# A change to a kernel

A Trainium2 kernel in raw Bass. Each change is traced through the code before it is run; then its result is given, and at the end why.

## The inputs

The reference program's inputs, by name, type and shape:

~~~text
x: float32 [10000, 512]
src: int32 [15000]
dst: int32 [15000]
L0_gnn_W_l: float32 [512, 512]
L0_gnn_W_r: float32 [512, 512]
L0_gnn_att: float32 [8, 64]
L0_gnn_bias: float32 [512]
L0_ffn_Wr: float32 [512, 8]
L0_ffn_br: float32 [8]
L0_ffn_W1: float32 [8, 512, 32]
L0_ffn_b1: float32 [8, 32]
L0_ffn_W2: float32 [8, 32, 512]
L0_ffn_b2: float32 [8, 512]
L1_gnn_W: float32 [512, 512]
L1_gnn_b: float32 [512]
L1_ffn_hash_proj: float32 [4, 512, 64]
L1_ffn_W1: float32 [64, 512, 32]
L1_ffn_W2: float32 [64, 32, 512]
~~~

## The kernel

This version passes the check below. Parts that the changes do not touch are left out, as marked.

~~~python
import numpy as np
from contextlib import ExitStack
import concourse.bass as bass
from concourse import mybir
from concourse.alu_op_type import AluOpType as ALU
ACT = mybir.ActivationFunctionType
F32 = mybir.dt.float32
BF16 = mybir.dt.bfloat16
I32 = mybir.dt.int32
U32 = mybir.dt.uint32
AX = mybir.AxisListType
P = 128
N, D = 10000, 512
E = 15000
H, C = 8, 64
DK = D // P
NT = -(-N // P)
NP = NT * P
TAIL = N - (NT - 1) * P
CE = C + 1
XE = H * CE
AW = XE + H
EP, EC = 120, E // 120
ET = -(-E // P)
EQ = -(-ET // 4)
FL = EP * P
NONE = ET * P
NE, FH = 8, 32
FC = NE * FH
ME, MH, MF = 64, 4, 32
MC = ME * MF
CAP = 4 * N * 2 // ME
SLOTS = -(-CAP // P)
WR = 6
LISTED = (2 * N + ME * (P - 1)) // P
# ... lines 36 to 51 left out
def gnn_ffn(nc, x, xTt, src, dst, Wl, Wr, att, gbias, Wc0, b1c, W2e, b2e, WT, bG, hashp, M1, M2, out):
    ctx = ExitStack()
    with ctx:
        def sb(name, shape, dt=F32, on=None):
            return (on or ctx).enter_context(nc.sbuf_tensor(name, shape, dt))
        phase = []
        def sem(name):
            phase.append(nc.alloc_semaphore(name=name))
            return phase[-1]
# ... lines 61 to 65 left out
        def sems(name, n):
            return [sem(f"{name}{i}") for i in range(n)]
        psum = ctx.enter_context(nc.psum_tensor("psum", [P, 8, 512], F32))
        bank = [psum[:, i, :] for i in range(8)]
        pair = [psum[:, 4 + 2 * i:6 + 2 * i, 0:XE // 2] for i in range(2)]
# ... lines 71 to 73 left out
        EO = nc.dram_tensor("edge_sums0", [NONE + 16, AW], F32).ap()
        X2 = nc.dram_tensor("x2_rows", [NP, D], F32).ap()
        GR = nc.dram_tensor("gcn_rows", [NP, D], F32).ap()
        EO2 = nc.dram_tensor("edge_sums1", [NONE + 16, D], F32).ap()
# ... lines 78 to 80 left out
        ident = sb("ident", [P, P])
# ... lines 82 to 84 left out
        mhalf = sb("mhalf", [P, NT])
# ... lines 86 to 88 left out
        wc = sb("wc", [P, DK, FC + NE])
# ... lines 90 to 98 left out
        deg1 = sb("deg1", [P, NT])
        dis = sb("dis", [P, NT])
# ... lines 101 to 103 left out
        ones = sb("ones", [P, P])
        attc = sb("attc", [P, DK])
        attw = sb("attw", [P, 2, DK, 4 * H])
        mk = sb("mk", [P, P])
        mkn = sb("mkn", [P, P])
        mrow = sb("mrow", [P, 2], I32)
# ... lines 110 to 125 left out
        def heads(a, w=C):
            return a.rearrange("p (h c) -> p h c", h=H)[:, :, 0:w]
# ... lines 128 to 204 left out
        with nc.Block() as block:
            @block.sync
            def _(sp):
                def load(t):
                    s, n = t % 4, TAIL if t == NT - 1 else P
                    if t >= 4:
                        sp.wait_ge(a_mm, t - 3)
                    sp.dma_start(xT[:, s, :, :].rearrange("p k n -> p (k n)"), row(xTt, t)).then_inc(a_lt[s], 16)
                    if t >= 4:
                        sp.wait_ge(a_bn, t - 3)
                        sp.wait_ge(a_xb, t - 3)
                    sp.dma_start(xa[0:n, s, :], row(x, t, n)).then_inc(a_ld[s], 16)
                def store(t):
                    s = t % 4
                    sp.wait_ge(a_xl, t + 1)
                    sp.dma_start(row(XL, t), xl[:, s, :]).then_inc(a_st[s], 16)
                    sp.wait_ge(a_xr, t + 1)
                    sp.dma_start(row(XR, t), xr[:, s, :]).then_inc(a_sr[s], 16)
                    sp.wait_ge(a_xb, t + 1)
                    sp.dma_start(row(XX, t), xb[:, s, :]).then_inc(a_sb[s], 16)
                tiles_in_turn(NT, ((0, load), (4, store)))
                sp.wait_ge(w_rest, 9 * 16)
                sp.wait_ge(c_st, 48)
                for s in range(4):
                    sp.wait_ge(a_st[s], 16 * len(range(s, NT, 4)))
                    sp.wait_ge(a_sr[s], 16 * len(range(s, NT, 4)))
                    sp.wait_ge(a_sb[s], 16 * len(range(s, NT, 4)))
# ... lines 232 to 282 left out
            def _(pool):
# ... lines 284 to 317 left out
                def root(t):
# ... lines 319 to 325 left out
                    pool.tensor_tensor(rs[:, s, :], ve[:, s, :], mhalf[:, 0:1], ALU.pow).then_inc(a_rs, 1)
# ... lines 327 to 331 left out
                    pool.tensor_tensor(xsc[:, s, 0:1], minus1[:], nm[:, s, :], ALU.subtract)
                    pool.tensor_tensor(xsc[:, s, 1:2], rs[:, s, :], one[:], ALU.add).then_inc(a_sc, 1)
                def att_mul(t):
# ... lines 335 to 338 left out
                    if t >= 2:
# ... lines 340 to 351 stand in the diff
                nc.vector.tensor_copy(ef[:], ei[:]).then_inc(c_ef, 1)
# ... lines 353 to 356 left out
                def centre(w, b, n):
                    dve.wait_ge(a_cs, n)
                    nc.vector.scalar_tensor_tensor(w[:], bank[b].unsqueeze(1).to_broadcast([P, DK, D]), -1.0 / D, w[:],
# ... lines 360 to 487 left out
            def _(pe):
# ... lines 489 to 518 left out
                def tables(t):
                    if t == 7:
                        pe.wait_ge(c_dg, 1)
                        nc.tensor.matmul(bank[1][:, 0:EP], ones[0:EP, :], dgf[:], start=True, stop=True).then_inc(c_dgm, 1)
                        for a, rows in enumerate((win[:, 1, 0:P], win[:, 0, 0:P])):
                            last = nc.tensor.transpose(bank[6][:, a * EP:(a + 1) * EP], rows, ident[0:EP, 0:EP])
# ... lines 525 to 536 left out
        ml = sb("ml", [P, AW])
        mg = sb("mg", [P, AW])
# ... lines 539 to 544 left out
        mT = sb("mT", [P, 8, DK, P], F32, pb)
        mR = sb("mR", [P, 8, DK, P], F32, pb)
        pf = sb("pf", [P, 2, P], F32, pb)
        mx = sb("mx", [P, 2, P], F32, pb)
# ... lines 549 to 551 left out
        vv = sb("vv", [P, 8, XE], F32, pb)
# ... lines 553 to 559 stand in the diff
            return range(4 * u, min(4 * u + 4, ET)) if 0 <= u < EQ else ()
# ... lines 561 to 566 stand in the diff
                        sp.wait_ge(b_S, u - 1)
                    sp.dma_start(md[:, h, :, :].rearrange("p j c -> p (j c)"),
                                 FD[4 * u * P:4 * (u + 1) * P].partition_broadcast(P)).then_inc(b_md[h], 16)
                    if u >= 2:
                        sp.wait_ge(b_mx, u - 1)
                    sp.dma_start(rst[:, h, :], bass.AP(RRR.tensor, 4 * u * 2 * P, [[2 * P, 4], [0, P // 4], [1, 2 * P]]))\
                        .then_inc(b_rs[h], 16)
                def store(u):
# ... lines 575 to 589 stand in the diff
                    if w >= 16:
                        pool.wait_ge(b_v, w - 15)
                    pool.indirect_dma_start(gl[:, w % 16, :], None, XL, bass.IndirectOffsetOnAxis(idx[:, 0, w:w + 1], 0),
                                            bounds_check=NP - 1, oob_is_err=False).then_inc(b_gl[w % 16], 16)
                    if w >= 8:
                        pool.wait_ge(b_m, w - 7)
                    pool.indirect_dma_start(gr[:, w % 8, :], None, XR, bass.IndirectOffsetOnAxis(idx[:, 1, w:w + 1], 0),
                                            bounds_check=NP - 1, oob_is_err=False).then_inc(b_gr[w % 8], 16)
            @block.vector
            def _(dve):
                nc.vector.memset(ml[:], 0.0).then_inc(b_0, 1)
                nc.vector.memset(mg[:], 0.0).then_inc(b_0, 1)
# ... lines 602 to 626 left out
                def same_run(u):
                    h = u % 2
                    dve.wait_ge(b_md[h], 16 * (u // 2 + 1))
                    if u >= 2:
                        dve.wait_ge(b_s, 4 * (u - 1))
                    nc.vector.tensor_tensor(sm[:, h, :, :], md[:, h, :, :],
                                            kd[:, 4 * u:4 * u + 4].unsqueeze(2).to_broadcast([P, 4, P]),
                                            ALU.is_equal).then_inc(b_S, 1)
                def weigh(w):
                    u, j = w // 4, w % 4
                    dve.wait_ge(b_wt, u + 1)
                    if w >= 8:
                        dve.wait_ge(b_s, w - 7)
                    nc.vector.tensor_tensor(heads(vv[:, w % 8, :], CE)[:, :, 0:C], heads(gl[:, w % 16, :]),
                                            wt[:, u % 2, j, :].unsqueeze(2).to_broadcast([P, H, C]),
                                            ALU.mult).then_inc(b_v, 1)
                for u in range(EQ + 2):
                    ws, mid, old = quad(u), u - 1 if 1 <= u <= EQ else None, quad(u - 2)
                    for k in range(4):
                        for w in ws[k:k + 1]:
                            both(w)
                        if k == 1 and mid is not None:
# ... lines 649 to 651 left out
                        for w in old[k:k + 1]:
                            weigh(w)
                        if k == 0 and mid is not None:
# ... lines 655 to 661 stand in the diff
                    pe.wait_ge(b_m, w + 1)
                    if w >= 2:
                        pe.wait_ge(b_mT, w - 1)
                    tr4(bank[w % 2], me[:, w % 4, :]).then_inc(b_t, 1)
                def logits(u):
                    pe.wait_ge(b_mT, quad(u)[-1] + 1)
                    if u >= 2:
                        pe.wait_ge(b_mo, u - 1)
                    for a, rows in enumerate((mT, mR)):
                        for k in range(DK):
                            for w in quad(u):
                                j = w % 4
                                last = nc.tensor.matmul(bank[2 + u % 2][32 * j:32 * j + 32, 0:P], attw[:, a, k, :],
# ... lines 675 to 677 left out
                def weights(u):
# ... lines 679 to 681 left out
                    nc.tensor.transpose(bank[2 + h][:, 2 * P:3 * P], mx[:, h, :], ident[:]).then_inc(b_et, 1)
                def sums(w):
                    u, j = w // 4, w % 4
                    pe.wait_ge(b_S, u + 1)
                    pe.wait_ge(b_v, w + 1)
                    pe.wait_ge(b_wo, u + 1)
                    if w >= 2:
                        pe.wait_ge(b_r, w - 1)
                    for a in range(2):
                        last = nc.tensor.matmul(pair[w % 2][:, a, :], sm[:, u % 2, j, :],
                                                vv[:, w % 8, a * XE // 2:(a + 1) * XE // 2], start=True, stop=True)
                    last.then_inc(b_s, 1)
                for u in range(EQ + 2):
                    ws, mid, old = quad(u), u - 1 if 1 <= u <= EQ else None, quad(u - 2)
                    if mid is not None:
                        logits(mid)
                    for k in range(4):
                        for w in ws[k:k + 1]:
                            turn(w)
                        if k == 3 and mid is not None:
                            weights(mid)
                        for w in old[k:k + 1]:
                            sums(w)
            @block.scalar
            def _(act):
                def turned(w):
                    act.wait_ge(b_t, w + 1)
                    if w >= 8:
                        act.wait_ge(b_at, w // 4 - 1)
                    act.activation(mR[:, w % 8, :, :].rearrange("p k n -> p (k n)"), bank[w % 2], ACT.Relu)
                    act.activation(mT[:, w % 8, :, :].rearrange("p k n -> p (k n)"), bank[w % 2], ACT.Copy)\
                        .then_inc(b_mT, 1)
                def expo(u):
                    h = u % 2
                    act.wait_ge(b_d, u + 1)
                    if u >= 2:
                        act.wait_ge(b_et, u - 1)
                    act.activation(ea[:, h, :], dd[:, h, :], ACT.Exp).then_inc(b_e, 1)
                def of_heads(a):
                    return a.rearrange("p (j m) -> p j m", j=4)[:, :, 0:H]
                def largest(u):
                    h = u % 2
                    act.wait_ge(b_et, u + 1)
                    if u >= 2:
                        act.wait_ge(b_v, 4 * (u - 1))
                    act.activation(wt[:, h, :, :], of_heads(bank[2 + h][:, P:2 * P]), ACT.Copy).then_inc(b_wt, 1)
                    if u >= 2:
                        act.wait_ge(b_s, 4 * (u - 1))
                    act.activation(vv[:, 4 * h:4 * h + 4, :].rearrange("p j (h c) -> p j h c", h=H)[:, :, :, C],
# ... lines 731 to 736 stand in the diff
                    act.wait_ge(b_s, w + 1)
                    act.activation(eo[:, u % 2, j, 0:XE].rearrange("p (a c) -> p a c", a=2), pair[w % 2], ACT.Copy)\
                        .then_inc(b_r, 1)
                for u in range(EQ + 2):
                    ws, mid, old = quad(u), u - 1 if 1 <= u <= EQ else None, quad(u - 2)
                    for k in range(4):
                        for w in ws[k:k + 1]:
# ... lines 744 to 746 left out
                        for w in old[k:k + 1]:
# ... lines 748 to 847 stand in the diff
        li = sb("li", [P, 4, D], F32, pc)
        mxn = sb("mxn", [P, 4, H], F32, pc)
        df = sb("df", [P, 2, 4, H], F32, pc)
        fe = sb("fe", [P, 2, 2, 4, H], F32, pc)
        rd = sb("rd", [P, 4, H], F32, pc)
# ... lines 853 to 863 left out
        hb = sb("hb", [P, 2, FC + NE], F32, pc)
# ... lines 865 to 867 left out
        hm = sb("hm", [P, 2, FC + P], F32, pc)
        hT = sb("hT", [P, 2, FC // P, P], F32, pc)
        hTb = sb("hTb", [P, 2, P], BF16, pc)
# ... lines 871 to 876 stand in the diff
         c_tr1, c_x1T, c_up, c_hb, c_m8, c_i8, c_ix, c_oh, c_hm, c_trh, c_hT, c_dn, c_x2, c_nm2, c_sq2, c_ve2, c_rs2,
         c_sc, c_gs, c_b2) = (
            sem("c_" + n) for n in ("mn df f s den rd w ta ts o ex xq x1 nm sq ve rs tr1 x1T up hb m8 i8 ix oh hm "
                                    "trh hT dn x2 nm2 sq2 ve2 rs2 sc gs b2").split())
# ... lines 881 to 897 left out
        with nc.Block() as block:
            @block.sync
            def _(sp):
                def load(t):
                    s = t % 4
                    if t >= 4:
                        sp.wait_ge(c_xq, t - 3)
                    sp.dma_start(xx[:, s, :], row(XX, t)).then_inc(c_ld[s], 16)
                    if t >= 4:
                        sp.wait_ge(c_ts, t - 3)
                    sp.dma_start(li[:, s, :], row(XL, t)).then_inc(c_ll[s], 16)
                def store_x2(t):
                    sp.wait_ge(c_x2, t + 1)
                    sp.dma_start(row(X2, t), x2[:, t % 12, :]).then_inc(c_sx[t % 12], 16)
                def store_g(t):
                    sp.wait_ge(c_gs, t + 1)
                    sp.dma_start(row(GR, t), gs[:, t % 6, :]).then_inc(c_sg[t % 6], 16)
                tiles_in_turn(NT, ((0, load), (16, store_x2), (26, store_g)))
                for s in range(12):
                    sp.wait_ge(c_sx[s], 16 * len(range(s, NT, 12)))
                for s in range(6):
                    sp.wait_ge(c_sg[s], 16 * len(range(s, NT, 6)))
            @block.gpsimd
            def _(pool):
# ... lines 922 to 948 left out
                def minus_mean2(b):
                    n = slice(0, last4(b) - 4 * b)
# ... lines 951 to 955 left out
                def root2(b):
                    n = slice(0, last4(b) - 4 * b)
# ... lines 958 to 960 left out
                    pool.wait_ge(c_ve2, b + 1)
# ... lines 962 to 967 stand in the diff
                    if t + 9 < NT:
                        edge_rows(t + 9)
                tiles_in_turn(NT, ((3, average), (9, pairwise(root1)), (6, pairwise(minus_mean1)), (15, fourwise(minus_mean2)),
                                    (20, fourwise(root2)), (1, later_rows)))
            @block.vector
            def _(dve):
                nc.vector.tensor_copy(b2p[:], b2[:]).then_inc(c_b2, 1)
                dve.wait_ge(c_b2, 1)
# ... lines 976 to 986 stand in the diff
                    return slice(4 * b, last4(b)), slice(0, last4(b) - 4 * b)
                def larger(b):
                    own, n = group(b)
# ... lines 990 to 993 left out
                    nc.vector.tensor_tensor(mxn[:, n, :], ai[:, ring4(b), XE:AW][:, n, :], selfa[:, own, :], ALU.max)\
                        .then_inc(c_mn, 1)
                def below(b):
                    own, n = group(b)
# ... lines 998 to 1004 left out
                def edge_share(b):
                    own, n = group(b)
# ... lines 1007 to 1009 left out
                def weight_sum(b):
                    own, n = group(b)
# ... lines 1012 to 1103 left out
                def slopes(b):
                    own, n = slice(4 * b, last4(b)), slice(0, last4(b) - 4 * b)
# ... lines 1106 to 1114 left out
                def shifts_up(b):
                    own, n = slice(4 * b, last4(b)), slice(0, last4(b) - 4 * b)
                    dve.wait_ge(c_sc, 3 * b + 2)
                    nc.vector.tensor_tensor(sB[:, b % 5, 6, n], sB[:, b % 5, 6, n], dis[:, own], ALU.add).then_inc(c_sc, 1)
                tiles_in_turn(NT, (
                    (11, hidden), (5, negative), (0, once(larger, 0)), (21, fourwise(slopes)), (11, best), (2, listed_part),
                    (0, once(below, 0)), (21, fourwise(shifts)), (11, its_number), (2, self_part),
                    (0, once(edge_share, 1)), (21, fourwise(shifts_up)), (11, number_f), (4, positive),
                    (0, once(weight_sum, 1)), (11, one_hot), (0, once(inverse, 1)), (14, add_experts), (11, routed),
# ... lines 1124 to 1130 stand in the diff
                        pe.wait_ge(c_x1T, t - 1)
                    tr4(bank[4 * (t % 2)], x1[:, t % 10, :]).then_inc(c_tr1, 1)
                def up(t):
# ... lines 1134 to 1136 left out
                    mm4(bank[1 + 4 * (t % 2)][:, 0:FC + NE], x1T[:, t % 2, :, :], wc).then_inc(c_up, 1)
                def turn_h(t):
# ... lines 1139 to 1142 left out
                    tr4(bank[2 + 4 * h], hm[:, h, :], FC // P + 1).then_inc(c_trh, 1)
                def down(t):
# ... lines 1145 to 1148 left out
                    for k in range(FC // P):
                        nc.tensor.matmul(bank[3 + 4 * h], hT[:, h, k, :], w2[:, k, :], start=(k == 0), stop=False)
                    nc.tensor.matmul(bank[3 + 4 * h], hTb[:, h, :], b2p[:], start=False, stop=True).then_inc(c_dn, 1)
# ... lines 1152 to 1157 stand in the diff
                    if b >= 2:
                        act.wait_ge(c_ts, 4 * (b - 1))
                        act.wait_ge(c_ta, 4 * (b - 1))
                    act.activation(fe[:, b % 2, :, n, :], df[:, :, n, :], ACT.Exp).then_inc(c_f, 1)
# ... lines 1162 to 1164 left out
                def exp_of(t):
# ... lines 1166 to 1168 left out
                    act.activation(mi[:, t % 2, :], oc[:, t % 3, :], ACT.Exp).then_inc(c_ex, 1)
# ... lines 1170 to 1198 left out
                def scaled(t):
# ... lines 1200 to 1202 left out
                    act.activation(gs[:, t % 6, :], x2[:, t % 12, :], ACT.Identity, scale=sum2(t, 5),
# ... lines 1204 to 1207 left out
        pd = ExitStack()
        nl = sb("nl", [P, D])
        ng = sb("ng", [P, D])
# ... lines 1211 to 1217 stand in the diff
            @block.sync
            def _(sp):
# ... lines 1220 to 1231 stand in the diff
                    if w >= 8:
                        pool.wait_ge(d_s, w - 7)
                    pool.indirect_dma_start(gg[:, w % 8, :], None, GR, bass.IndirectOffsetOnAxis(idx[:, 0, w:w + 1], 0),
                                            bounds_check=NP - 1, oob_is_err=False).then_inc(d_ld[w % 8], 16)
            @block.vector
            def _(dve):
                nc.vector.memset(nl[:], 0.0).then_inc(d_0, 1)
                nc.vector.memset(ng[:], 0.0).then_inc(d_0, 1)
                for u in range(EQ):
                    if u == 4:
                        dve.wait_ge(d_hs, 1)
                        nc.vector.scalar_tensor_tensor(hp[:], bank[7][:, 0:MH * ME].unsqueeze(1).to_broadcast([P, DK, MH * ME]),
                                                       -1.0 / D, hp[:], ALU.mult, ALU.add).then_inc(d_wc, 1)
                    if u == 6:
                        dve.wait_ge(d_ws, 1)
                        nc.vector.scalar_tensor_tensor(wg[:], bank[6].unsqueeze(1).to_broadcast([P, DK, D]), -1.0 / D, wg[:],
                                                       ALU.mult, ALU.add).then_inc(d_wc, 1)
                    dve.wait_ge(d_md, u + 1)
                    if u >= 2:
                        dve.wait_ge(d_s, 4 * (u - 1))
# ... lines 1252 to 1258 stand in the diff
                def heads_of(u):
                    if u >= 2:
                        pe.wait_ge(d_S, u - 1)
                    for j in range(4):
                        w = 4 * u + j
                        last = nc.tensor.matmul(bank[4 + u % 2][:, j * P:(j + 1) * P],
                                                ident[0:EP, w:w + 1].to_broadcast([EP, P]), win[:, 0, 0:P],
                                                start=True, stop=True)
                    last.then_inc(d_md, 1)
                heads_of(0)
                for w in range(ET):
# ... lines 1270 to 1276 left out
                    if w == 8:
                        for k in range(DK):
                            last = nc.tensor.matmul(bank[7][:, 0:MH * ME], ones[:], hp[:, k, :], start=(k == 0),
                                                    stop=(k == DK - 1))
                        last.then_inc(d_hs, 1)
                    if w == 14:
                        for k in range(DK):
                            last = nc.tensor.matmul(bank[6], ones[:], wg[:, k, :], start=(k == 0), stop=(k == DK - 1))
                        last.then_inc(d_ws, 1)
# ... lines 1286 to 1288 left out
            def _(act):
                for w in range(ET):
# ... lines 1291 to 1322 stand in the diff
        IDX = nc.dram_tensor("slot_tokens", [(ME * SLOTS + LISTED), P], I32).ap()
# ... lines 1324 to 1367 left out
        cc = sb("cc", [P, ME], F32, pe_)
# ... lines 1369 to 1374 left out
        tab = sb("tab", [P, 4], F32, pe_)
# ... lines 1376 to 1381 stand in the diff
            sems("e_" + n, k) for n, k in (("ld", 4), ("lx", 8), ("le", 8), ("s3", 8), ("sn", 4), ("id", 1)))
        (e_co, e_lo, e_0, e_y, e_try, e_yT, e_g, e_z, e_r, e_x3, e_nm, e_sq, e_ve, e_rs, e_n3, e_tr, e_nT, e_lg, e_lc, e_m8, e_i8,
         e_cd, e_ab, e_ti, e_at, e_rk, e_pk, e_sl, e_oh, e_vm, e_os, e_cu, e_pre, e_jk, e_pl, e_tw, e_p2, e_k1,
         e_k2, e_w, e_i, e_is, e_sk, e_tot, e_w1) = (
            sem("e_" + n) for n in ("co lo 0 y try yT g z r x3 nm sq ve rs n3 tr nT lg lc m8 i8 cd ab ti at rk pk sl oh vm os "
                                    "cu pre jk pl tw p2 k1 k2 w i is sk tot w1").split())
# ... lines 1388 to 1403 left out
        with nc.Block() as block:
# ... lines 1405 to 1439 left out
            def _(pool):
# ... lines 1441 to 1451 left out
                def edge_rows(t):
# ... lines 1453 to 1455 left out
                    pool.indirect_dma_start(ea2[:, t % 8, :], None, EO2, bass.IndirectOffsetOnAxis(nodeq[:, t:t + 1], 0),
                                            bounds_check=NONE, oob_is_err=False).then_inc(e_le[t % 8], 16)
                def enter(t):
                    pool.wait_ge(e_w, t // 4 + 1)
                    pool.wait_ge(e_is, 16)
                    for k in range(2):
                        pool.indirect_dma_start(IDXF, bass.IndirectOffsetOnAxis(sl3[:, k, t:t + 1], 0),
                                                sl3[:, 2, t:t + 1], None, bounds_check=ME * SLOTS * P - 1,
                                                oob_is_err=False).then_inc(e_id[0], 16)
# ... lines 1465 to 1470 left out
                def root(t):
# ... lines 1472 to 1476 left out
                        pool.wait_ge(e_n3, t - 3)
# ... lines 1478 to 1483 stand in the diff
                pool.memset(idr[:], 0).then_inc(e_lo, 1)
# ... lines 1485 to 1492 left out
                for c in range(2):
                    pool.indirect_dma_start(idr[:, c, :], None, IDX, bass.IndirectOffsetOnAxis(tid[:, c:c + 1], 0),
                                            bounds_check=ME * SLOTS + LISTED - 1, oob_is_err=False)\
                        .then_inc(g_ld, 16)
# ... lines 1497 to 1502 stand in the diff
                def both(t):
# ... lines 1504 to 1679 left out
                for c in range(2):
# ... lines 1681 to 1685 left out
                    then(nc.vector.tensor_tensor(tt[:, c, 2:3], ntl[:, c:c + 1], tt[:, c, 1:2], ALU.subtract))
# ... lines 1687 to 1695 left out
                nc.vector.tensor_copy(ids[:], bank[1][:, 0:2 * P]).then_inc(g_rw, 1)
# ... lines 1697 to 1702 stand in the diff
                        pe.wait_ge(e_yT, t)
# ... lines 1704 to 1821 left out
            def _(sp):
                sp.wait_ge(z_0, 1)
                sp.dma_start(YL[LISTED * P:LISTED * P + P, :], zrow[:]).then_inc(z_st, 16)
                for g in range(EARLY, NG):
                    if g >= WR:
                        sp.wait_ge(p_dn, tiles(g - WR)[-1] + 1)
                    for t in tiles(g):
                        down_weights(sp, t)
            @block.gpsimd
            def _(pool):
                pool.memset(zrow[:], 0.0).then_inc(z_0, 1)
                for t in range(LISTED):
                    if t < 8:
                        pool.wait_ge(p_clear, t + 1)
                    if t >= 8:
                        pool.wait_ge(p_tr, t - 7)
                    pool.indirect_dma_start(xg[:, t % 8, :], None, XN3, bass.IndirectOffsetOnAxis(ids[:, t:t + 1], 0),
                                            bounds_check=NP - 1, oob_is_err=False).then_inc(p_ld[t % 8], 16)
# ... lines 1840 to 1971 left out
            def _(sp):
                def load(b):
                    if b >= 3:
                        sp.wait_ge(q_st[b % 3], 16 * (b // 3))
                    n = len(members(b))
                    sp.dma_start(qx[:, b % 3, 0:n, :], X3[4 * b * P:(4 * b + n) * P, :].rearrange("(t p) c -> p t c", p=P))\
                        .then_inc(q_x[b % 3], 16)
                def store(b):
                    sp.wait_ge(q_b, members(b)[-1] + 1)
                    n = sum(1 for t in members(b) if t < NT - 1)
                    if n < len(members(b)):
                        sp.dma_start(out[(NT - 1) * P:N, :], qx[0:TAIL, b % 3, n, :]).then_inc(q_st[b % 3], 16)
                    sp.dma_start(out[4 * b * P:(4 * b + n) * P, :].rearrange("(t p) c -> p t c", p=P),
                                 qx[:, b % 3, 0:n, :]).then_inc(q_st[b % 3], 16)
                for b in range(NG4 + 1):
                    if b < NG4:
                        load(b)
                    if b >= 1:
                        store(b - 1)
                for k in range(3):
                    sp.wait_ge(q_st[k], 16 * (len(range(k, NG4, 3)) + ((NG4 - 1) % 3 == k)))
            @block.gpsimd
            def _(pool):
                for b in range(NG4):
                    if b >= 3:
                        pool.wait_ge(q_ix, b - 2)
                        pool.wait_ge(q_b, members(b - 3)[-1] + 1)
                    for t in members(b):
                        for k in range(2):
                            pool.indirect_dma_start(q0[:, b % 3, t % 4, k, :], None, YL,
                                                    bass.IndirectOffsetOnAxis(qs[:, b % 3, t % 4, k:k + 1], 0),
                                                    bounds_check=LISTED * P, oob_is_err=False)\
                                .then_inc(q_ld[b % 3], 16)
# ... lines 2005 to 2075 left out
~~~

## The check

Each version is built for the chip and then run in the instruction-level simulator with its race detector on. The run must end, and the outputs must be finite and agree with the reference within bounds. A version can fail by a data race, a semaphore race, a deadlock, NaN or inf, wrong values, a read of memory that it has not written, or a refusal by the build. The simulator fills memory that was never written with NaN and refuses most reads of bytes that still belong to an earlier tile.

## Change 1, to the kernel above

~~~diff
--- before.py
+++ after.py
@@ -340,12 +340,13 @@
                         pool.wait_ge(a_al, t - 1)
                     pool.tensor_tensor(la[:, h, :], mm[:, h, :], att_b[:], ALU.mult).then_inc(a_la, 1)
                 def degrees(t):
-                    if t == NT - 1:
+                    if t >= NT - 5:
+                        piece = slice(16 * (t - NT + 5), min(16 * (t - NT + 6), NT))
                         pool.wait_ge(h_deg, 2)
-                        pool.tensor_tensor(dis[:], deg1[:], mhalf[:], ALU.pow).then_inc(a_dis, 1)
+                        pool.tensor_tensor(dis[:, piece], deg1[:, piece], mhalf[:, piece], ALU.pow).then_inc(a_dis, 1)
                 tiles_in_turn(NT, ((0, root), (3, att_mul), (0, degrees)))
                 pool.wait_ge(a_sc, NT)
-                pool.wait_ge(a_dis, 1)
+                pool.wait_ge(a_dis, 5)
             @block.vector
             def _(dve):
                 dve.wait_ge(c_int, 32)
@@ -553,7 +554,7 @@
         wt = sb("wt", [P, 2, 4, H], F32, pb)
         eo = sb("eo", [P, 2, 4, AW], F32, pb)
         b_gl, b_gr = sems("b_gl", 16), sems("b_gr", 8)
-        b_md, b_rs, b_st = sems("b_md", 2), sems("b_rs", 2), sems("b_st", 2)
+        b_md, b_rs, b_st, b_bd = sems("b_md", 2), sems("b_rs", 2), sems("b_st", 2), sems("b_bd", 2)
         (b_m, b_t, b_mT, b_at, b_pf, b_mx, b_d, b_e, b_et, b_wt, b_wo, b_mo, b_S, b_v, b_s, b_r, b_0) = (
             sem("b_" + n) for n in "m t mT at pf mx d e et wt wo mo S v s r 0".split())
         def quad(u):
@@ -561,6 +562,7 @@
         with nc.Block() as block:
             @block.sync
             def _(sp):
+                sp.wait_ge(b_0, 2)
                 def tables(u):
                     h = u % 2
                     if u >= 2:
@@ -575,15 +577,21 @@
                     ws = quad(u)
                     sp.wait_ge(b_r, ws[-1] + 1)
                     sp.wait_ge(b_mo, u + 1)
+                    for w in ws:
+                        sp.dma_start(ml[w:w + 1, :], eo[P - 1:P, u % 2, w % 4, :]).then_inc(b_bd[u % 2], 16)
+                        sp.dma_start(mg[w:w + 1, :], eo[0:1, u % 2, w % 4, :]).then_inc(b_bd[u % 2], 16)
                     sp.dma_start(EO[ws[0] * P:(ws[-1] + 1) * P, :].rearrange("(j p) c -> p j c", p=P),
                                  eo[:, u % 2, 0:len(ws), :]).then_inc(b_st[u % 2], 16)
                 for u in range(EQ + 2):
+                    if u < 2:
+                        sp.wait_ge(b_gr[4 * u + 3], 16)
                     if u < EQ:
                         tables(u)
                     if u >= 2:
                         store(u - 2)
                 for k in range(2):
                     sp.wait_ge(b_st[k], 16 * len(range(k, EQ, 2)))
+                    sp.wait_ge(b_bd[k], 32 * sum(len(quad(u)) for u in range(k, EQ, 2)))
             @block.gpsimd
             def _(pool):
                 for w in range(ET):
@@ -655,7 +663,6 @@
                             same_run(mid)
                         if k == 1 and mid is not None:
                             maxima(mid)
-                dve.wait_ge(b_0, 2)
             @block.tensor
             def _(pe):
                 def turn(w):
@@ -731,6 +738,7 @@
                                    of_heads(bank[2 + h][:, P:2 * P]), ACT.Copy).then_inc(b_wo, 1)
                     if u >= 2:
                         act.wait_ge(b_st[h], 16 * (u // 2))
+                        act.wait_ge(b_bd[h], 128 * (u // 2))
                     act.activation(eo[:, h, :, XE:AW], of_heads(bank[2 + h][:, 2 * P:3 * P]), ACT.Copy).then_inc(b_mo, 1)
                 def results(w):
                     u, j = w // 4, w % 4
@@ -748,100 +756,6 @@
                             results(w)
                     if mid is not None:
                         largest(mid)
-        pm = ExitStack()
-        mdg = sb("mdg", [P, H, P], F32, pm)
-        mxm = sb("mxm", [P, H, P], F32, pm)
-        mgt = sb("mgt", [P, H, P], F32, pm)
-        mmx = sb("mmx", [P, 2, H], F32, pm)
-        mfo = sb("mfo", [P, H], F32, pm)
-        (m_cs, m_cc, m_ld, m_dg, m_x, m_ad, m_c, m_e, m_t, m_ev, m_s, m_f, m_st) = (
-            sem("m_" + n) for n in "cs cc ld dg x ad c e t ev s f st".split())
-        with nc.Block() as block:
-            @block.gpsimd
-            def _(pool):
-                for k in range(2):
-                    pool.wait_ge(b_st[k], 16 * len(range(k, EQ, 2)))
-                pool.indirect_dma_start(ml[:], None, EO, bass.IndirectOffsetOnAxis(mrow[:, 1:2], 0),
-                                        bounds_check=ET * P - 1, oob_is_err=False).then_inc(m_ld, 16)
-                pool.indirect_dma_start(mg[:], None, EO, bass.IndirectOffsetOnAxis(mrow[:, 0:1], 0),
-                                        bounds_check=ET * P - 1, oob_is_err=False).then_inc(m_ld, 16)
-                pool.wait_ge(m_f, 3)
-                pool.indirect_dma_start(EO, bass.IndirectOffsetOnAxis(mrow[:, 0:1], 0), mg[:], None,
-                                        bounds_check=ET * P - 1, oob_is_err=False).then_inc(m_st, 16)
-                pool.wait_ge(m_st, 16)
-            @block.vector
-            def _(dve):
-                dve.wait_ge(m_cs, 1)
-                nc.vector.scalar_tensor_tensor(wc[:], bank[7][:, 0:FC + NE].unsqueeze(1).to_broadcast([P, DK, FC + NE]),
-                                               -1.0 / D, wc[:], ALU.mult, ALU.add).then_inc(m_cc, 1)
-                dve.wait_ge(m_cc, 1)
-                dve.wait_ge(m_ld, 32)
-                for a in range(2):
-                    own = slice(4 * a, 4 * a + 4)
-                    nc.vector.tensor_tensor(mdg[:, own, :], ident[:].unsqueeze(1).to_broadcast([P, 4, P]),
-                                            ml[:, XE + 4 * a:XE + 4 * a + 4].unsqueeze(2).to_broadcast([P, 4, P]), ALU.mult)\
-                        .then_inc(m_dg, 1)
-                for a in range(2):
-                    dve.wait_ge(m_x, a + 1)
-                    nc.vector.tensor_tensor(mxm[:, 4 * a:4 * a + 4, :], bank[a].rearrange("p (h v) -> p h v", h=4),
-                                            mkn[:].unsqueeze(1).to_broadcast([P, 4, P]), ALU.add).then_inc(m_ad, 1)
-                for a in range(2):
-                    dve.wait_ge(m_ad, a + 1)
-                    nc.vector.tensor_reduce(mmx[:, 0, 4 * a:4 * a + 4], mxm[:, 4 * a:4 * a + 4, :], AX.X, ALU.max)\
-                        .then_inc(m_c, 1)
-                dve.wait_ge(m_c, 2)
-                nc.vector.tensor_tensor(mmx[:, 1, :], mmx[:, 0, :], mg[:, XE:AW], ALU.max).then_inc(m_c, 1)
-                dve.wait_ge(m_c, 3)
-                for a in range(2):
-                    own = slice(4 * a, 4 * a + 4)
-                    nc.vector.tensor_tensor(mxm[:, own, :], mxm[:, own, :],
-                                            mmx[:, 1, own].unsqueeze(2).to_broadcast([P, 4, P]), ALU.subtract).then_inc(m_c, 1)
-                nc.vector.tensor_tensor(mfo[:], mg[:, XE:AW], mmx[:, 1, :], ALU.subtract).then_inc(m_c, 1)
-                dve.wait_ge(m_e, 3)
-                nc.vector.tensor_tensor(heads(mg[:, 0:XE], CE), heads(mg[:, 0:XE], CE),
-                                        mfo[:].unsqueeze(2).to_broadcast([P, H, CE]), ALU.mult).then_inc(m_f, 1)
-                dve.wait_ge(m_c, 6)
-                nc.vector.tensor_copy(mg[:, XE:AW], mmx[:, 1, :]).then_inc(m_f, 1)
-                dve.wait_ge(m_f, 2)
-                dve.wait_ge(m_s, 1)
-                nc.vector.tensor_tensor(mg[:, 0:XE].rearrange("p (a c) -> p a c", a=2),
-                                        mg[:, 0:XE].rearrange("p (a c) -> p a c", a=2), pair[0], ALU.add)\
-                    .then_inc(m_f, 1)
-            @block.tensor
-            def _(pe):
-                pe.wait_ge(b_r, ET)
-                pe.wait_ge(b_mo, EQ)
-                for k in range(DK):
-                    last = nc.tensor.matmul(bank[7][:, 0:FC + NE], ones[:], wc[:, k, :], start=(k == 0), stop=(k == DK - 1))
-                last.then_inc(m_cs, 1)
-                for a in range(2):
-                    pe.wait_ge(m_dg, a + 1)
-                    nc.tensor.matmul(bank[a], ones[:], mdg[:, 4 * a:4 * a + 4, :].rearrange("p h v -> p (h v)"),
-                                     start=True, stop=True).then_inc(m_x, 1)
-                for a in range(2):
-                    pe.wait_ge(m_e, a + 1)
-                    for h in range(4):
-                        last = nc.tensor.transpose(bank[2 + a][:, h * P:(h + 1) * P], mxm[:, 4 * a + h, :], ident[:])
-                    last.then_inc(m_t, 1)
-                for a in range(2):
-                    pe.wait_ge(m_ev, a + 1)
-                    for h in range(4 * a, 4 * a + 4):
-                        last = nc.tensor.matmul(pair[0][:, a, h % 4 * CE:(h % 4 + 1) * CE], mgt[:, h, :],
-                                                ml[:, h * CE:(h + 1) * CE], start=True, stop=True)
-                last.then_inc(m_s, 1)
-            @block.scalar
-            def _(act):
-                for a in range(2):
-                    act.wait_ge(m_c, 4 + a)
-                    act.activation(mxm[:, 4 * a:4 * a + 4, :].rearrange("p h v -> p (h v)"),
-                                   mxm[:, 4 * a:4 * a + 4, :].rearrange("p h v -> p (h v)"), ACT.Exp).then_inc(m_e, 1)
-                act.wait_ge(m_c, 6)
-                act.activation(mfo[:], mfo[:], ACT.Exp).then_inc(m_e, 1)
-                for a in range(2):
-                    act.wait_ge(m_t, a + 1)
-                    act.activation(mgt[:, 4 * a:4 * a + 4, :].rearrange("p h v -> p (h v)"), bank[2 + a], ACT.Copy)\
-                        .then_inc(m_ev, 1)
-        pm.close()
         end_phase(pb)
         pc = ExitStack()
         ai = sb("ai", [P, 12, AW], F32, pc)
@@ -871,6 +785,12 @@
         b2r = sb("b2r", [P, D], F32, pc)
         b2m = sb("b2m", [P, D], BF16, pc)
         x2 = sb("x2", [P, 12, D], F32, pc)
+        mxm = x2[:, 0:2, :].rearrange("p a (h v) -> p (a h) v", v=P)
+        mgt = x2[:, 2:4, :].rearrange("p a (h v) -> p (a h) v", v=P)
+        mmx = x2[:, 4, 0:2 * H].rearrange("p (a h) -> p a h", a=2)
+        mfo = x2[:, 5, 0:H]
+        m_x, m_ad, m_c, m_e, m_t, m_ev, m_s, m_f, m_st, m_cs, m_cc = (
+            sem("m_" + n) for n in "x ad c e t ev s f st cs cc".split())
         gs = sb("gs", [P, 6, D], F32, pc)
         c_ld, c_ll, c_le, c_sx, c_sg = (sems("c_" + n, k) for n, k in (("ld", 4), ("ll", 4), ("le", 12), ("sx", 12), ("sg", 6)))
         (c_mn, c_df, c_f, c_s, c_den, c_rd, c_w, c_ta, c_ts, c_o, c_ex, c_xq, c_x1, c_nm, c_sq, c_ve, c_rs,
@@ -962,6 +882,10 @@
                     if b >= 5:
                         pool.wait_ge(c_sc, 3 * (b - 4))
                     pool.tensor_tensor(sB[:, b % 5, 4, n], sB[:, b % 5, 3, n], mhalf[:, n], ALU.pow).then_inc(c_rs2, 1)
+                pool.wait_ge(m_f, 3)
+                pool.indirect_dma_start(EO, bass.IndirectOffsetOnAxis(mrow[:, 0:1], 0), mg[:], None,
+                                        bounds_check=ET * P - 1, oob_is_err=False).then_inc(m_st, 16)
+                pool.wait_ge(m_st, 16)
                 for t in range(9):
                     edge_rows(t)
                 def later_rows(t):
@@ -976,11 +900,40 @@
                 nc.vector.tensor_tensor(b2r[:], b2[:], b2p[:], ALU.subtract).then_inc(c_b2, 1)
                 dve.wait_ge(c_b2, 2)
                 nc.vector.tensor_copy(b2m[:], b2r[:]).then_inc(c_b2, 1)
+                for a in range(2):
+                    dve.wait_ge(m_x, a + 1)
+                    nc.vector.tensor_tensor(mxm[:, 4 * a:4 * a + 4, :], bank[a].rearrange("p (h v) -> p h v", h=4),
+                                            mkn[:].unsqueeze(1).to_broadcast([P, 4, P]), ALU.add).then_inc(m_ad, 1)
+                for a in range(2):
+                    dve.wait_ge(m_ad, a + 1)
+                    nc.vector.tensor_reduce(mmx[:, 0, 4 * a:4 * a + 4], mxm[:, 4 * a:4 * a + 4, :], AX.X, ALU.max)\
+                        .then_inc(m_c, 1)
+                dve.wait_ge(m_c, 2)
+                nc.vector.tensor_tensor(mmx[:, 1, :], mmx[:, 0, :], mg[:, XE:AW], ALU.max).then_inc(m_c, 1)
+                dve.wait_ge(m_c, 3)
+                for a in range(2):
+                    own = slice(4 * a, 4 * a + 4)
+                    nc.vector.tensor_tensor(mxm[:, own, :], mxm[:, own, :],
+                                            mmx[:, 1, own].unsqueeze(2).to_broadcast([P, 4, P]), ALU.subtract).then_inc(m_c, 1)
+                nc.vector.tensor_tensor(mfo[:], mg[:, XE:AW], mmx[:, 1, :], ALU.subtract).then_inc(m_c, 1)
+                dve.wait_ge(m_e, 3)
+                nc.vector.tensor_tensor(heads(mg[:, 0:XE], CE), heads(mg[:, 0:XE], CE),
+                                        mfo[:].unsqueeze(2).to_broadcast([P, H, CE]), ALU.mult).then_inc(m_f, 1)
+                dve.wait_ge(m_c, 6)
+                nc.vector.tensor_copy(mg[:, XE:AW], mmx[:, 1, :]).then_inc(m_f, 1)
+                dve.wait_ge(m_cs, 1)
+                nc.vector.scalar_tensor_tensor(wc[:], bank[7][:, 0:FC + NE].unsqueeze(1).to_broadcast([P, DK, FC + NE]),
+                                               -1.0 / D, wc[:], ALU.mult, ALU.add).then_inc(m_cc, 1)
                 dve.wait_ge(c_b2, 3)
                 nc.vector.tensor_copy(b2p[32:64, :], b2m[32:64, :]).then_inc(c_b2, 1)
                 nc.vector.tensor_tensor(b2r[64:96, :], b2r[64:96, :], b2m[64:96, :], ALU.subtract).then_inc(c_b2, 1)
                 dve.wait_ge(c_b2, 5)
                 nc.vector.tensor_copy(b2p[64:96, :], b2r[64:96, :]).then_inc(c_b2, 1)
+                dve.wait_ge(m_f, 2)
+                dve.wait_ge(m_s, 1)
+                nc.vector.tensor_tensor(mg[:, 0:XE].rearrange("p (a c) -> p a c", a=2),
+                                        mg[:, 0:XE].rearrange("p (a c) -> p a c", a=2), pair[0], ALU.add)\
+                    .then_inc(m_f, 1)
                 def ring4(b):
                     return slice(4 * (b % 3), 4 * (b % 3) + 4)
                 def group(b):
@@ -1124,7 +1077,28 @@
                     (0, once(shares, 1))))
             @block.tensor
             def _(pe):
+                for a in range(2):
+                    for h in range(4):
+                        last = nc.tensor.matmul(bank[a][:, h * P:(h + 1) * P],
+                                                ml[:, XE + 4 * a + h:XE + 4 * a + h + 1].to_broadcast([P, P]), ident[:],
+                                                start=True, stop=True)
+                    last.then_inc(m_x, 1)
+                for k in range(DK):
+                    last = nc.tensor.matmul(bank[7][:, 0:FC + NE], ones[:], wc[:, k, :], start=(k == 0), stop=(k == DK - 1))
+                last.then_inc(m_cs, 1)
+                for a in range(2):
+                    pe.wait_ge(m_e, a + 1)
+                    for h in range(4):
+                        last = nc.tensor.transpose(bank[2 + a][:, h * P:(h + 1) * P], mxm[:, 4 * a + h, :], ident[:])
+                    last.then_inc(m_t, 1)
+                for a in range(2):
+                    pe.wait_ge(m_ev, a + 1)
+                    for h in range(4 * a, 4 * a + 4):
+                        last = nc.tensor.matmul(pair[0][:, a, h % 4 * CE:(h % 4 + 1) * CE], mgt[:, h, :],
+                                                ml[:, h * CE:(h + 1) * CE], start=True, stop=True)
+                last.then_inc(m_s, 1)
                 pe.wait_ge(c_b2, 6)
+                pe.wait_ge(m_cc, 1)
                 def turn1(t):
                     pe.wait_ge(c_x1, t + 1)
                     if t >= 2:
@@ -1152,6 +1126,16 @@
                 tiles_in_turn(NT, ((8, turn1), (9, up), (12, turn_h), (13, down)))
             @block.scalar
             def _(act):
+                for a in range(2):
+                    act.wait_ge(m_c, 4 + a)
+                    act.activation(mxm[:, 4 * a:4 * a + 4, :].rearrange("p h v -> p (h v)"),
+                                   mxm[:, 4 * a:4 * a + 4, :].rearrange("p h v -> p (h v)"), ACT.Exp).then_inc(m_e, 1)
+                act.wait_ge(m_c, 6)
+                act.activation(mfo[:], mfo[:], ACT.Exp).then_inc(m_e, 1)
+                for a in range(2):
+                    act.wait_ge(m_t, a + 1)
+                    act.activation(mgt[:, 4 * a:4 * a + 4, :].rearrange("p h v -> p (h v)"), bank[2 + a], ACT.Copy)\
+                        .then_inc(m_ev, 1)
                 def exp_shift(b):
                     n = slice(0, last4(b) - 4 * b)
                     act.wait_ge(c_df, 2 * b + 2)
@@ -1211,7 +1195,7 @@
         gg = sb("gg", [P, 8, D], F32, pd)
         sm2 = sb("sm2", [P, 2, 4, P], F32, pd)
         go = sb("go", [P, 3, 4, D], F32, pd)
-        d_ld, d_st = sems("d_ld", 8), sems("d_st", 3)
+        d_ld, d_st, d_bd = sems("d_ld", 8), sems("d_st", 3), sems("d_bd", 3)
         d_md, d_S, d_s, d_out, d_ws, d_hs, d_wc, d_0 = (
             sem("d_" + n) for n in ("md", "S", "s", "out", "ws", "hs", "wc", "0"))
         with nc.Block() as block:
@@ -1220,12 +1204,17 @@
                 def store(u):
                     ws = quad(u)
                     sp.wait_ge(d_out, ws[-1] + 1)
+                    for w in ws:
+                        sp.dma_start(nl[w:w + 1, :], go[P - 1:P, u % 3, w % 4, :]).then_inc(d_bd[u % 3], 16)
+                        sp.dma_start(ng[w:w + 1, :], go[0:1, u % 3, w % 4, :]).then_inc(d_bd[u % 3], 16)
                     sp.dma_start(EO2[ws[0] * P:(ws[-1] + 1) * P, :].rearrange("(j p) c -> p j c", p=P),
                                  go[:, u % 3, 0:len(ws), :]).then_inc(d_st[u % 3], 16)
+                sp.wait_ge(d_0, 2)
                 for u in range(EQ):
                     store(u)
                 for k in range(3):
                     sp.wait_ge(d_st[k], 16 * len(range(k, EQ, 3)))
+                    sp.wait_ge(d_bd[k], 32 * sum(len(quad(u)) for u in range(k, EQ, 3)))
             @block.gpsimd
             def _(pool):
                 for w in range(ET):
@@ -1252,7 +1241,6 @@
                     nc.vector.tensor_tensor(sm2[:, u % 2, :, :], bank[4 + u % 2].rearrange("p (j c) -> p j c", j=4),
                                             kd[:, 4 * u:4 * u + 4].unsqueeze(2).to_broadcast([P, 4, P]),
                                             ALU.is_equal).then_inc(d_S, 1)
-                dve.wait_ge(d_0, 2)
                 dve.wait_ge(d_wc, 2)
             @block.tensor
             def _(pe):
@@ -1291,32 +1279,9 @@
                     u, j = w // 4, w % 4
                     if j == 0 and u >= 3:
                         act.wait_ge(d_st[u % 3], 16 * (u // 3))
+                        act.wait_ge(d_bd[u % 3], 128 * (u // 3))
                     act.wait_ge(d_s, w + 1)
                     act.activation(go[:, u % 3, j, :], bank[j], ACT.Copy).then_inc(d_out, 1)
-        n_ld, n_s, n_f, n_st = (sem("n_" + n) for n in "ld s f st".split())
-        with nc.Block() as block:
-            @block.gpsimd
-            def _(pool):
-                for k in range(3):
-                    pool.wait_ge(d_st[k], 16 * len(range(k, EQ, 3)))
-                pool.indirect_dma_start(nl[:], None, EO2, bass.IndirectOffsetOnAxis(mrow[:, 1:2], 0),
-                                        bounds_check=ET * P - 1, oob_is_err=False).then_inc(n_ld, 16)
-                pool.indirect_dma_start(ng[:], None, EO2, bass.IndirectOffsetOnAxis(mrow[:, 0:1], 0),
-                                        bounds_check=ET * P - 1, oob_is_err=False).then_inc(n_ld, 16)
-                pool.wait_ge(n_f, 1)
-                pool.indirect_dma_start(EO2, bass.IndirectOffsetOnAxis(mrow[:, 0:1], 0), ng[:], None,
-                                        bounds_check=ET * P - 1, oob_is_err=False).then_inc(n_st, 16)
-                pool.wait_ge(n_st, 16)
-            @block.vector
-            def _(dve):
-                dve.wait_ge(n_ld, 32)
-                dve.wait_ge(n_s, 1)
-                nc.vector.tensor_tensor(ng[:], bank[0], ng[:], ALU.add).then_inc(n_f, 1)
-            @block.tensor
-            def _(pe):
-                pe.wait_ge(d_out, ET)
-                pe.wait_ge(n_ld, 32)
-                nc.tensor.matmul(bank[0], mk[:], nl[:], start=True, stop=True).then_inc(n_s, 1)
         end_phase(pd)
         X3 = nc.dram_tensor("x3_rows", [NP, D], F32).ap()
         XN3 = nc.dram_tensor("n3_rows", [NP, D], F32).ap()
@@ -1376,6 +1341,7 @@
         tid = sb("tid", [P, 2], I32, pe_)
         idr = sb("idr", [P, 2, P], I32, pe_)
         idf = sb("idf", [P, 2, P], F32, pe_)
+        n_s, n_f, n_st = (sem("n_" + n) for n in "s f st".split())
         g_c = sem("g_c")
         g_ld, g_t, g_tr, g_rw, g_rw2 = (sem(n) for n in ("g_ld", "g_t", "g_tr", "g_rw", "g_rw2"))
         e_ld, e_lx, e_le, e_s3, e_sn, e_id = (
@@ -1478,6 +1444,10 @@
                     pool.tensor_tensor(sE[:, s, 4:5], sE[:, s, 3:4], mhalf[:, 0:1], ALU.pow).then_inc(e_rs, 1)
                     pool.wait_ge(e_rs, 2 * t + 1)
                     pool.tensor_tensor(sE[:, s, 5:6], sE[:, s, 4:5], sE[:, s, 1:2], ALU.mult).then_inc(e_rs, 1)
+                pool.wait_ge(n_f, 1)
+                pool.indirect_dma_start(EO2, bass.IndirectOffsetOnAxis(mrow[:, 0:1], 0), ng[:], None,
+                                        bounds_check=ET * P - 1, oob_is_err=False).then_inc(n_st, 16)
+                pool.wait_ge(n_st, 16)
                 for t in range(4):
                     edge_rows(t)
                 pool.memset(skipi[:], int(SKIP)).then_inc(e_sk, 1)
@@ -1497,6 +1467,8 @@
             @block.vector
             def _(dve):
                 nc.vector.memset(cum[:, 0, 0, :], 0.0).then_inc(e_0, 1)
+                dve.wait_ge(n_s, 1)
+                nc.vector.tensor_tensor(ng[:], bank[0], ng[:], ALU.add).then_inc(n_f, 1)
                 dve.wait_ge(e_0, 1)
                 dve.wait_ge(e_lo, 2)
                 dve.wait_ge(e_i, 4)
@@ -1697,6 +1669,7 @@
                 dve.wait_ge(g_rw, 2)
             @block.tensor
             def _(pe):
+                nc.tensor.matmul(bank[0], mk[:], nl[:], start=True, stop=True).then_inc(n_s, 1)
                 def turn_y(t):
                     pe.wait_ge(e_y, t + 1)
                     if t >= 1:
~~~

### Trace

1. The hunks, in order.
- `degrees`: one `pow` becomes five column pieces of `dis`. The last wait on `a_dis` becomes 5.
- Phase B: adds `b_bd` (2), an early sync wait on `b_0`, row DMAs from `eo` into `ml`/`mg`, waits on `b_gr[3]`/`b_gr[7]`, final `b_bd` waits and a scalar-engine wait on `b_bd[h]`. It drops the vector wait on `b_0`.
- The whole `pm` block goes, with its buffers, semaphores and waits.
- Phase C: `mxm`, `mgt`, `mmx`, `mfo` become views of `x2`. The `m_` work moves to the heads of the queues, using banks 0-5 and 7, `ml`, `mg`, `wc` and `EO`.
- Phase D: adds `d_bd` (3), row DMAs from `go` into `nl`/`ng` and matching waits. The `n_` block goes.
- Phase E: takes the `mk`/`nl` matmul, the add into `ng` and the scatter to `EO2`.

2. Degrees. NT = 79, so t = 74..78 gives columns 0:16, 16:32, 32:48, 48:64 and 64:79. The pieces are disjoint and complete, and five increments meet `pool.wait_ge(a_dis, 5)`. Could `pool.wait_ge(h_deg, 2)` at t = 74 rather than 78 block? Pool then holds back roots 75 onwards until `h_deg` is 2. The increments of `h_deg` are in left-out lines, so this stays a residual risk. No printed line makes it a cycle. No other wait on `a_dis` is printed.

3. Phase B row copies. ET = 118, EQ = 30, and quad 29 holds windows 116 and 117. `ml[w:w+1, :]` and `eo[P - 1:P, u % 2, w % 4, :]` are both [1, 528]. Are the sources complete? `results` writes columns 0:XE and increments `b_r`; the activation of XE:AW increments `b_mo`. `store` waits for `ws[-1] + 1` and `u + 1`, which covers both. Are the destinations free? `sp.wait_ge(b_0, 2)` puts both memsets first, and partitions 118..127 keep their zeros.

4. Reuse of `eo`. Each full quad adds 4·2·16 = 128. At u = 2 the scalar engine wants `b_bd[0]` ≥ 128, all of quad 0. At u = 15 it wants 128·7 on slot 1, quads 1,3,..,13. At u = 29 it wants 128·14, quads 1,3,..,27, all full. Could a later DMA fill the count? `store(u)` needs `b_mo` ≥ u+1, which follows this wait, so only the required DMAs are in flight. The page on DMA says that sharing a semaphore is a hazard when a later DMA can supply the missing count; here the wait is for everything issued. `results(u)` comes after `largest(u)` in scalar program order, so its columns are covered too. The last sync waits are 32·60 for slot 0 and 32·58 for slot 1, equal to what is issued.

5. The added gather waits. At u = 0 sync waits for `b_gr[3]`, at u = 1 for `b_gr[7]`. Pool gathers windows 0..7 with no condition, since its waits begin at w = 8 and w = 16. So neither can deadlock. The next increment of `b_gr[3]` comes from w = 11 behind `b_m` ≥ 4; the value 16 cannot be made up of mixed partial counts if `both(3)` takes its gather first, a line left out that any correct use of `gr` needs.

6. Do the direct copies equal the removed gathers? Those used `mrow[:, 1:2]` and `mrow[:, 0:1]`, bounded by ET·P−1. The build of `mrow` is left out. The copies agree if the rows are w·128+127 and a row of window w's first run, whose rows all hold the same sums and maximum as row w·128; partition 118 then gives 15104 or more, out of bounds, so it keeps its zeros as now. The scatter still uses `mrow[:, 0:1]`.

7. The removed waits. `pe.wait_ge(b_r, ET)` and `pe.wait_ge(b_mo, EQ)` protected PSUM. The last sync `store` waits for `b_r` = 118 and `b_mo` = 30, then sync joins the end of phase B. The body of `end_phase` is left out; it frees memory and the phase's semaphores, and phase C already overlays pb's buffers behind it. Under that join, PE's unguarded reads of `ml` and its writes to banks 0, 1 and 7 are ordered. The removed vector wait on `b_0` is replaced by sync's.

8. Phase C operands. The new matmul has stationary `ml` column broadcast to [128,128] and moving `ident`: out[i, j] = Σ ml[k]·ident[k, j] = ml[j], the same matrix as ones times the diagonal. A broadcast stationary operand is in SBUF and occurs already as `ident[0:EP, w:w+1].to_broadcast([EP, P])`. Four `start=True` groups share a bank on disjoint columns. The PSUM page says that a start clears the bits but not the data, and nothing accumulates afterwards, so values stay.

9. Views. `x2[:, 0:2, :]` is 1024 contiguous values, eight heads of 128. `mgt` is rows 2:4, `mmx` 16 values in row 4, `mfo` 8 in row 5. None overlap. Each is written before it is read: `mxm` by the mask add, `mmx` by reduce and max, `mfo` by the subtract, `mgt` by scalar copies.

10. Counts and cycle check. PE gives `m_x` 1 and 2, then `m_cs`. Vector reaches `m_ad` 2, `m_c` 2, 3, then 4, 5, 6. Scalar uses 4, 5, 6 and gives `m_e` 3. PE needs `m_e` 1 and 2, gives `m_t`; scalar gives `m_ev`; PE gives `m_s`. Vector's wait on `m_cs` is already satisfiable, `m_cc` follows, and `c_b2` reaches 6 before vector waits for `m_s`. PE waits for `c_b2` 6 and `m_cc` only after `m_s`. No cycle.

11. Vector's same-engine dependencies. The page on VectorE warns that the drain does not make reads after writes safe. Reduce waits `m_ad`; max waits `m_c` 2; subtracts wait `m_c` 3; the mg product waits `m_e` 3; the maximum copy waits `m_c` 6; the final add waits `m_f` 2. Each is closed by a semaphore.

12. PSUM overlap. Vector reads bank 0 while PE fills 1, and bank 7 only after `m_cs`; scalar reads bank 2 while PE fills 3. `pair[0]` is banks 4 and 5, read after `m_s`. May `turn1(1)` write bank 4 under that read? Pool waits `m_f` 3 before any `edge_rows`, whose data x1 needs, so `c_x1` follows the read. The same chain protects bank 0 and the `x2` views against the first x2 tile. `up` reads `wc` after `m_cc`, and bank 7 in `down(1)` also follows it.

13. `EO`: pool scatters after `m_f` 3, waits `m_st` 16, then gathers. The gathers cannot read old rows. `mg` is not written afterwards.

14. Phase D. Slot u%3: at u = 3 the wait is 128 for quad 0; at u = 15, 640 on slot 0 for quads 0,3,..,12; at u = 29, 128·9 on slot 2 for quads 2..26. The final slot 2 value is 32·38. `sp.wait_ge(d_0, 2)` precedes all stores, and `store` waits `d_out`, covering `go` and banks 0..3 before the phase ends.

15. Phase E. PE's first matmul reads finished `mk` and `nl`; vector waits `n_s`, adds bank 0 (one PSUM input) to `ng`, gives `n_f`; pool scatters, waits `n_st`, then gathers `EO2`. Vector's stop on `n_s` depends on nobody, so no cycle. Later transposes of y need those edge rows, so bank 0 is read by then. Other early use of bank 0 in left-out lines is not visible.

16. Weighing. Nothing printed fails. The riskiest new access is PE's unguarded read of `ml` in phase C, closed by `sp.wait_ge(b_bd[k], ...)` before the phase end. Residual doubts are the earlier `h_deg` wait, which could hang, and the unseen `mrow` values. The forecast is that the check is met.

Verdict before the run: it passes the check (chance of passing: 80 in 100).

### Result

The version passed the check.

## Why change 1 passed

A near version failed with a data race:

~~~text
PsumBankConflict: PSUM bank conflict (core 0): DVE READ(psum) and the earlier PE WRITE(psum) both use PSUM bank 4, partitions 0-31, and nothing orders them: the earlier instruction is PE instruction #1355 and engine DVE is only synchronized with PE instructions through #1350.
Prior Instruction I-8678 :  PE Matmult wait:S[b_r]>=23 out=[dt.float32@psum_set+2048:[[4096, 128], [1, 260]]] in=[dt.float32@vv_set:[[4160, 128], [1, 260]], dt.float32@sm_set:[[1024, 128], [1, 128]]] start_tensor_calc=True stop_tensor_calc=True tile_size=(128, 128) tile_position=(0, 0) 
[cut]
~~~

From that version to this one (the hunks that bear on the fault; 5 others are left out):

~~~diff
--- before.py
+++ after.py
@@ -652,11 +651,4 @@
                 for u in range(EQ + 2):
                     ws, mid, old = quad(u), u - 1 if 1 <= u <= EQ else None, quad(u - 2)
-                    if u == 9:
-                        dve.wait_ge(b_ws, 1)
-                        for a in range(2):
-                            own = slice(a * HC, (a + 1) * HC)
-                            sums_of = bank[4 + a][:, XE // 2:XE // 2 + HC]
-                            nc.vector.scalar_tensor_tensor(wc[:, :, own], sums_of.unsqueeze(1).to_broadcast([P, DK, HC]),
-                                                           -1.0 / D, wc[:, :, own], ALU.mult, ALU.add).then_inc(b_wc, 1)
                     for k in range(4):
                         for w in ws[k:k + 1]:
@@ -712,11 +703,4 @@
                     if mid is not None:
                         logits(mid)
-                    if u == 8:
-                        pe.wait_ge(b_r, old[0])
-                        for a in range(2):
-                            for k in range(DK):
-                                last = nc.tensor.matmul(bank[4 + a][:, XE // 2:XE // 2 + HC], ones[:],
-                                                        wc[:, k, a * HC:(a + 1) * HC], start=(k == 0), stop=(k == DK - 1))
-                        last.then_inc(b_ws, 1)
                     for k in range(4):
                         for w in ws[k:k + 1]:
@@ -932,9 +922,7 @@
                 dve.wait_ge(m_c, 6)
                 nc.vector.tensor_copy(mg[:, XE:AW], mmx[:, 1, :]).then_inc(m_f, 1)
-                nc.vector.tensor_copy(b2p[:], b2[:]).then_inc(c_b2, 1)
-                dve.wait_ge(c_b2, 1)
-                nc.vector.tensor_tensor(b2r[:], b2[:], b2p[:], ALU.subtract).then_inc(c_b2, 1)
-                dve.wait_ge(c_b2, 2)
-                nc.vector.tensor_copy(b2m[:], b2r[:]).then_inc(c_b2, 1)
+                dve.wait_ge(m_cs, 1)
+                nc.vector.scalar_tensor_tensor(wc[:], bank[7][:, 0:FC + NE].unsqueeze(1).to_broadcast([P, DK, FC + NE]),
+                                               -1.0 / D, wc[:], ALU.mult, ALU.add).then_inc(m_cc, 1)
                 dve.wait_ge(c_b2, 3)
                 nc.vector.tensor_copy(b2p[32:64, :], b2m[32:64, :]).then_inc(c_b2, 1)
@@ -1096,4 +1084,7 @@
                                                 start=True, stop=True)
                     last.then_inc(m_x, 1)
+                for k in range(DK):
+                    last = nc.tensor.matmul(bank[7][:, 0:FC + NE], ones[:], wc[:, k, :], start=(k == 0), stop=(k == DK - 1))
+                last.then_inc(m_cs, 1)
                 for a in range(2):
                     pe.wait_ge(m_e, a + 1)
@@ -1108,4 +1099,5 @@
                 last.then_inc(m_s, 1)
                 pe.wait_ge(c_b2, 6)
+                pe.wait_ge(m_cc, 1)
                 def turn1(t):
                     pe.wait_ge(c_x1, t + 1)
~~~

The fragile place is the `wc` column sum, moved from the removed `pm` block to the head of phase C. PE fills `bank[7][:, 0:FC + NE]` and increments `m_cs`. DVE reads the bank after `dve.wait_ge(m_cs, 1)`. Until `pe.wait_ge(m_cc, 1)`, PE writes only banks 2, 3, 4 and 5, and `up` and `down` come after that wait. So no PE write can meet the DVE read, and `up` cannot read an uncentred `wc`.

The near version put the sums in `bank[4 + a][:, XE // 2:XE // 2 + HC]` during phase B. PE incremented `b_ws` and went on to `sums(24)`. That is the matmul in the message: its `S[b_r]>=23` is `w - 1`, and offset 2048 is bank 4. DVE, at `u == 9`, had waited only for `b_ws`, and nothing held PE until `b_wc`. The columns were disjoint (0 to 259 against 260 on), but the bank was the same. The message states the deciding rule, and the PSUM page agrees: two engines must be ordered per bank and quadrant, not per address. The DVE partner is likely the `scalar_tensor_tensor` on `wc`, since the message is cut.

On a chip. No chip run of this version is shown, and a pass in the simulator leaves that open.

The trace in hindsight. The forecast was right. Step 12 decides it: it puts both the `wc` read in `up` and the bank 7 write of `down(1)` after `m_cc`, while step 10 places `m_cs` and finds no cycle. Step 16 ranks the `ml` read as riskiest; the near run points at the `wc` sum instead, which step 12 had already closed. The pass settles the doubts of steps 2 and 6 for this check: the earlier `h_deg` wait does not hang, and the direct row copies give accepted values. Step 5 (`both` taking its gather), step 7 (`end_phase`) and step 12 (x1 needing `edge_rows`) rest partly on left-out lines.

To carry over. When a PE sum read by DVE is moved into a running phase, list every PE write to that bank between the increment that releases the reader and PE's wait for the reader; disjoint columns of one bank do not separate them.
